# A change to a kernel

A Trainium2 kernel in raw Bass. Each change is traced through the code before it is run; then its result is given, and at the end why.

## The inputs

The reference program's inputs, by name, type and shape:

~~~text
x: float32 [32, 56, 128]
ctx_1024: float32 [32, 1500, 128]
L0_attn_Wq: float32 [128, 128]
L0_attn_Wk: float32 [128, 128]
L0_attn_Wv: float32 [128, 128]
L0_attn_Wa: float32 [128, 16]
L0_attn_Wg: float32 [128, 128]
L0_attn_Wo: float32 [128, 128]
L0_attn_A_log: float32 [16]
L0_attn_dt_bias: float32 [16]
L0_attn_rms_w: float32 [8]
L0_xattn_Wq: float32 [128, 128]
L0_xattn_bq: float32 [128]
L0_xattn_Wk: float32 [128, 128]
L0_xattn_bk: float32 [128]
L0_xattn_Wv: float32 [128, 128]
L0_xattn_bv: float32 [128]
L0_ffn_Wr: float32 [8, 128]
L0_ffn_Wg: float32 [8, 512, 128]
L0_ffn_Wu: float32 [8, 512, 128]
L0_ffn_Wd: float32 [8, 128, 512]
L1_attn_wq: float32 [128, 128]
L1_attn_wk: float32 [128, 128]
L1_attn_wv: float32 [128, 128]
L1_attn_wo: float32 [128, 128]
L1_xattn_Wq: float32 [128, 128]
L1_xattn_bq: float32 [128]
L1_xattn_Wk: float32 [128, 128]
L1_xattn_bk: float32 [128]
L1_xattn_Wv: float32 [128, 128]
L1_xattn_bv: float32 [128]
L1_xattn_Wo: float32 [128, 128]
L1_xattn_bo: float32 [128]
L1_ffn_router_w: float32 [128, 8]
L1_ffn_w1: float32 [8, 128, 512]
L1_ffn_b1: float32 [8, 512]
L1_ffn_w2: float32 [8, 512, 128]
L1_ffn_b2: float32 [8, 128]
L1_ffn_sw1: float32 [128, 512]
L1_ffn_sb1: float32 [512]
L1_ffn_sw2: float32 [512, 128]
L1_ffn_sb2: float32 [128]
~~~

## The kernel

This version passes the check below. Parts that the changes do not touch are left out, as marked.

~~~python
from contextlib import ExitStack
import numpy as np
import concourse.bass as bass
from concourse import mybir
F32 = mybir.dt.float32
F32R = mybir.dt.float32r
ALU = mybir.AluOpType
ACT = mybir.ActivationFunctionType
AX_X = mybir.AxisListType.X
B, L, D = 32, 56, 128
NT = B * L
S = 1500
# ... lines 13 to 310 left out
                            mm = nc.tensor.matmul(g.ps[:, 2 + k, 0:CW], c_["after"], dm[u][:, 8 * k:8 * k + 8, :], start=True, stop=True)
# ... lines 312 to 994 left out
                        q = p - 2
                        p_turned.wait(act, q)
                        pved.wait(act, q - 1)
                        p_copied.inc(nc.scalar.copy(pt[:].rearrange("p (a n) i -> p a (n i)", a=2), g.ps[:, 2:4, :]))
                    if scores:
                        v_out.wait(act, p)
                        pved.wait(act, p - 2)
                        v_copied.inc(nc.scalar.copy(vs[u][:], g.bank(0)[:, 0:2 * D].rearrange("p (k d) -> p k d", k=2)))
                staged(act, PAIRS, slot)
            @block.vector
            def _(dve):
                for u in range(2):
                    nc.vector.memset(pp[u][:], 0.0).then_inc(padded, 1)
                dve.wait_ge(padded, 2)
                give(dve, hidden, peaked, summed, divided, own, reduced)
                def slot(p, u, h, scores, weights, sums):
                    if scores:
                        scored.wait(dve, p)
                        divided.wait(dve, p - 2)
                        hidden.inc(nc.vector.tensor_tensor(ss[u][:].rearrange("p (n h) i -> p n h i", n=2),
                                                           g.ps[:, 4:6, 0:CW].rearrange("p n (h i) -> p n h i", i=L),
                                                           spread(spread(c_["hide"], 1, 8), 1, 2), ALU.add))
                        hidden.wait(dve, p)
                        centred.wait(dve, p - 2)
                        peaked.inc(nc.vector.tensor_reduce(st[:, u, 0, :], ss[u][:], AX_X, ALU.max))
                    if weights:
                        q, a = p - 1, ss[1 - u]
                        exped.wait(dve, q)
                        summed.inc(nc.vector.tensor_reduce(st[:, 1 - u, 1, :], a[:], AX_X, ALU.add))
                        summed.wait(dve, q, 1)
                        summed.inc(nc.vector.reciprocal(st[:, 1 - u, 2, :], st[:, 1 - u, 1, :]))
                        summed.wait(dve, q, 2)
                        p_turned.wait(dve, q - 2)
                        divided.inc(nc.vector.tensor_tensor(pp[1 - u][:, :, 0:L], a[:], spread(st[:, 1 - u, 2, :], 2, L), ALU.mult))
                    if sums:
                        q = p - 2
                        pved.wait(dve, q)
                        reduced.wait(dve, q - 1)
                        mask = c_["head_in_group"].rearrange("p (n v) -> p v n", v=2)
                        for k in range(2):
                            t = nc.vector.tensor_tensor(om[:, k], g.ps[:, 6:8, k * 2 * L:(k + 1) * 2 * L].rearrange("p v (n i) -> p v n i", i=L),
                                                        spread(mask, 3, L), ALU.mult)
                        own.inc(t)
                        own.wait(dve, q)
                        reduced.inc(nc.vector.tensor_reduce(ot[:, bass.ds(q * (2 * L), 2 * L)].rearrange("p (k i) -> p k i", k=2),
                                                            om[:].rearrange("p k v n i -> p k i (v n)"), AX_X, ALU.add))
                staged(dve, PAIRS, slot)
                reduced.wait(dve, PAIRS - 1)
        project_back(g, "roto", g.w["RwoT"][:], ot[:])
def head_attention(g):
    nc, c_ = g.nc, g.c
    scale = DH ** -0.5
    QW = HG * L
    V9 = DH + 1
    PEAKS = 2 * G * 3
    with ExitStack() as ctx:
        sem = lambda n: g.semaphore(f"hat_{n}")
        flow = lambda n, per=1: Flow(sem(n), per)
        sb = lambda n, s, t=F32: ctx.enter_context(nc.sbuf_tensor(f"hat_{n}", s, t))
        ct = [sb(f"ct{u}", [128, S]) for u in range(2)]
        kf, kl = sb("kf", [128, S]), sb("kl", [128, S], F32R)
        kh = [sb(f"kh{u}", [128, S], F32R) for u in range(2)]
        qn = sb("qn", [128, L], F32R)
        qm = [sb(f"qm{u}", [128, HG, L], F32R) for u in range(2)]
        k3 = [sb(f"k3{u}", [128, G, S], F32R) for u in range(2)]
        q3 = [sb(f"q3{u}", [128, G, QW], F32R) for u in range(2)]
        qf, qs = sb("qf", [96, G, L]), sb("qs", [96, G, L], F32R)
        vs = [sb(f"vs{u}", [SW, ST, H, V9]) for u in range(2)]
        pb = [sb(f"pb{k}", [SW, H * L]) for k in range(3)]
        tops, top = sb("tops", [128, 2 * G, 3]), sb("top", [128, 2 * G])
        om, on, rc = sb("om", [128, 3, L]), sb("on", [128, 2, L]), sb("rc", [128, 2, L])
        ot = sb("ot", [128, 2, NT])
        loaded, placed = ([sem(f"{n}{u}") for u in range(2)] for n in ("loaded", "placed"))
        (n_out, n_copied, n_spread, k_full, v_out, v_copied, q_out, q_split, q_spread, peak_out, peaked, topped, top_out, shifted, k_out, k_high, k_low,
         scored, exped, summed, own, picked, sum_out, inverted, normed) = (flow(n, k) for n, k in (
            ("n_out", 1), ("n_copied", 1), ("n_spread", 1), ("k_full", 3),
            ("v_out", 3), ("v_copied", 3), ("q_out", 1), ("q_split", 3), ("q_spread", 1), ("peak_out", PEAKS), ("peaked", PEAKS),
            ("topped", 1), ("top_out", 1), ("shifted", 1), ("k_out", 3), ("k_high", 3), ("k_low", 3),
            ("scored", ST), ("exped", ST), ("summed", ST), ("own", 1), ("picked", 2), ("sum_out", 1), ("inverted", 1), ("normed", 1)))
        projected, filled, added, biased = sem("projected"), sem("filled"), sem("added"), sem("biased")
# ... lines 1075 to 1081 stand in the diff
            @block.sync
            def _(sp):
                def slot(p, u, h, keys, maxima, sums):
                    if keys:
                        v_out.wait(sp, p - 2)
                        k_out.wait(sp, p - 2)
                        sp.dma_start(ct[u][:], g.d["ctxT"][p]).then_inc(loaded[u], 16)
                    if maxima:
                        q = p - 1
                        k_high.wait(sp, q)
                        k_low.wait(sp, q)
                        scored.wait(sp, q - 2)
                        for n, part in enumerate((kh[1 - u], kl, kh[1 - u])):
                            for j in range(G):
                                sp.dma_start(k3[1 - u][32 * n:32 * n + 32, j, :].bitcast(F32), part[32 * j:32 * j + 32, :].bitcast(F32)).then_inc(placed[1 - u], 16)
                staged(sp, B, slot)
            @block.tensor
            def _(pe):
                give(pe, n_out, v_out, q_out, peak_out, top_out, k_out, scored, summed, sum_out)
                pe.wait_ge(filled, 7)
                def sum_weights(q):
                    picked.wait(pe, q)
                    normed.wait(pe, q - 1)
                    nc.tensor.matmul(g.bank(MISC)[:, SUMS:SUMS + L], c_["spread_sum"], on[:, 0, :], start=True, stop=True)
                    sum_out.inc(nc.tensor.matmul(g.bank(MISC)[:, SUMS + L:SUMS + 2 * L], c_["spread_sum4"], on[:, 1, :], start=True, stop=True))
                def peaks(q, u, m0, n):
                    for m in range(m0, m0 + n):
                        peaked.wait(pe, *((q, m - 1) if m >= 2 else (q - 1, PEAKS - 1 + m)))
                        if m == 1:
                            shifted.wait(pe, q - 1)
                        j, r, c = peak_of(m)
                        peak_out.inc(nc.tensor.matmul(g.bank(PK + m % 2)[0:2 * L, 0:SB], qm[1 - u][32 * j:32 * j + 32, 2 * r:2 * r + 2, :],
                                                      kh[1 - u][32 * j:32 * j + 32, c * SB:(c + 1) * SB], start=True, stop=True))
                def weigh(q, u, t):
                    exped.wait(pe, q, t + 1)
                    if t == 0:
                        picked.wait(pe, q - 1)
                        v_copied.wait(pe, q)
                    for n, w in ((0, 3), (3, 1)):
                        for j in range(G):
                            mm = nc.tensor.matmul(g.bank(PV)[32 * j:32 * j + V9 * w, n * L:(n + w) * L],
                                                  vs[u][:, t, HG * j + n:HG * j + n + w, :].rearrange("p h e -> p (h e)"),
                                                  pb[t % 3][:, (HG * j + n) * L:(HG * j + n + w) * L],
                                                  start=(t == 0 and n == 0), stop=(t == ST - 1), skip_group_check=True)
                    summed.inc(mm)
                def slot(p, u, h, keys, maxima, sums):
                    for t in range(ST):
                        if sums:
                            q = p - 2
                            if t == 0:
                                q_spread.wait(pe, q)
                                shifted.wait(pe, q)
                                pe.wait_ge(placed[u], 12 * 16 * h)
                            exped.wait(pe, *((q, t - 1) if t >= 2 else (q - 1, ST - 1 + t)))
                            for j in range(G):
                                mm = nc.tensor.matmul(g.bank(2 * (t % 2) + j // 2)[0:SW, (j % 2) * QW:(j % 2 + 1) * QW],
                                                      k3[u][:, j, t * SW:(t + 1) * SW], q3[u][:, j, :], start=True, stop=True)
                            scored.inc(mm)
                        if maxima:
                            if t == 0:
                                n_spread.wait(pe, p - 1)
                                k_high.wait(pe, p - 1)
                            peaks(p - 1, u, BEFORE[t], min(2, AT[t]))
                        if maxima and 0 <= t - V_AT < 3:
                            n = t - V_AT
                            if n == 0:
                                k_full.wait(pe, p - 1)
                            else:
                                v_copied.wait(pe, p - 1, n)
                            for i in range(4 * n, 4 * n + 4):
                                mm = nc.tensor.matmul(g.bank(MISC)[0:SW, (i % 4) * D:(i % 4 + 1) * D], ct[1 - u][:, i * SW:(i + 1) * SW],
                                                      g.w["HWvT"][:], start=True, stop=True)
                            v_out.inc(mm)
                        if t == Q_AT:
                            if maxima:
                                v_copied.wait(pe, p - 1, 3)
                                for j in range(G):
                                    mm = nc.tensor.matmul(g.bank(MISC)[0:96, j * L:(j + 1) * L], g.w["HWq3"][:, 96 * j:96 * j + 96],
                                                          g.xn[:, bass.ds((p - 1) * L, L)], start=True, stop=True)
                                q_out.inc(mm)
# ... lines 1162 to 1180 left out
                        if maxima:
                            peaks(p - 1, u, BEFORE[t] + min(2, AT[t]), AT[t] - min(2, AT[t]))
# ... lines 1183 to 1575 left out
~~~

## The check

Each version is built for the chip and then run in the instruction-level simulator with its race detector on. The run must end, and the outputs must be finite and agree with the reference within bounds. A version can fail by a data race, a semaphore race, a deadlock, NaN or inf, wrong values, a read of memory that it has not written, or a refusal by the build. The simulator fills memory that was never written with NaN and refuses most reads of bytes that still belong to an earlier tile.

## Change 1, to the kernel above

~~~diff
--- before.py
+++ after.py
@@ -1075,7 +1075,7 @@
         MISC, PV, PK, LAST = 7, 6, 4, 5
         NEXT, SUMS = G * L, G * L + L
         V_AT, Q_AT, K_AT = 1, 5, 7
-        AT = [2, 3, 3, 3, 2, 1, 2, 3, 3, 2, 0, 0]
+        AT = [2, 2, 3, 3, 2, 2, 2, 2, 3, 2, 0, 0]
         BEFORE = [sum(AT[:t]) for t in range(ST)]
         peak_of = lambda m: (m % G, (m // G) % 2, m // (2 * G))
         with nc.Block() as block:
~~~

### Trace

1. The diff has one hunk, which alters one line. `AT` goes from `[2, 3, 3, 3, 2, 1, 2, 3, 3, 2, 0, 0]` to `[2, 2, 3, 3, 2, 2, 2, 2, 3, 2, 0, 0]`. Entries 1, 5 and 7 differ. `BEFORE` is derived from it. Through `peaks` it touches the indices m, banks `PK + m % 2` (4 and 5), and flows `peak_out` and `peaked`, both declared with `PEAKS` per trip.

2. Constants. `PEAKS = 2 * G * 3`. The wait `pe.wait_ge(placed[u], 12 * 16 * h)` counts the DMAs of three parts times G, so G = 4 and `PEAKS` = 24. `peak_of` agrees: m % 4, (m // 4) % 2 and m // 8 give 4 row groups, 2 head pairs and 3 column chunks, m from 0 to 23. `AT` has 12 entries, one per t in `range(ST)`.

3. Sums by hand. Old: 2+3+3+3+2+1+2+3+3+2+0+0 = 24, which matches. New: 2+2+3+3+2+2+2+2+3+2+0+0 = 23. New `BEFORE` is 0, 2, 4, 7, 10, 12, 14, 16, 18, 21, 23, 23.

4. Does the split into two calls make up the difference? The first is `peaks(p - 1, u, BEFORE[t], min(2, AT[t]))`; the second is `peaks(p - 1, u, BEFORE[t] + min(2, AT[t]), AT[t] - min(2, AT[t]))`. Together they issue exactly `AT[t]` matmuls. At t = 0: m 0, 1. At t = 5: m 12, 13. At t = 8: m 18, 19, then 20. At t = 9: m 21, 22. At t = 10 and 11: none. So m = 23, which is j = 3, r = 1, c = 2, is never issued. Each trip raises `peak_out` 23 times where its flow counts 24.

5. Are the indices that are issued still sound? They run 0 to 22 without gap or repeat, and banks alternate 4, 5. Within a trip `peaked.wait(pe, q, m - 1)` for m >= 2 asks that peak m - 2, the earlier user of the same bank, has been reduced. That closes reuse of the bank inside one trip; entries 1, 5 and 7 merely move some matmuls between turns.

6. Who depends on m = 23? The vector body of this function is left out. The declared counts show what it must deliver: `peaked` and `peak_out` each have 24 per trip, `topped` one, and `tops` is `[128, 2 * G, 3]`, 8 by 3 columns. `topped` condenses these into `top`, then `top_out` and `shifted` follow. First case: the vector side still runs 24 peaks. Its last wait for trip 0 needs `peak_out` at 24, and PE has given 23.

7. Could the next trip's first peak supply the missing count? Its own wait is `(q - 1, PEAKS - 1 + m)`, that is 23 at m = 0, which 23 reductions satisfy. But in the slot where trip 1's peaks run, `sums` is on with q = p - 2 = 0, and the code at t = 0 puts `shifted.wait(pe, q)` before `peaks`. Shifting trip 0 needs its finished maxima, which need peak 23. The vector queue waits for PE, and PE waits for the shift behind it. The Trainium skill's page on PSUM says that MATMULs start and complete in program order and that the VectorE queue is strict FIFO, so neither can step past.

8. Second case: the vector side also walks `AT` and reduces only 23. Then `peaked` stops at 23 in trip 0. In trip 1, `peaks` with m = 1 executes `peaked.wait(pe, 0, 24)`, while a vector wait for trip 1's first peak would ask for 25 on `peak_out` and PE has issued 24. Again both stop. Sooner still, a full-trip wait on `peaked` before the reduction of `tops` would stall at 23 of 24. Without such a wait, the unwritten column of `tops` would be read first; the left-out lines decide that.

9. Other places. The V and Q blocks use `V_AT` and `Q_AT`, untouched, and bank 7; their `v_copied` waits are independent of `AT`. No buffer grows and no operand shape changes, so legality and space are unaffected.

10. Weighing. The certain fault is one peak short in every trip, 23 against 24. On the printed lines it ends in PE waiting on `shifted` or `peaked` for counts that cannot arrive. A read of an unwritten `tops` column is possible only if the unseen vector code follows `AT` and does not wait for the full count. The forecast is a deadlock in the first trips.

Verdict before the run: it deadlocks (chance of passing: 2 in 100).

### Result

The version deadlocked.

~~~text
DeadlockException: Deadlock detected!
simulate(): machine quiescent with 10 timeline(s) still parked — deadlock:
  Core 0: DVE waits for PE, PE waits for DVE.
  The program has branches, so an instruction said to be still to come may never run.
  Core 0: DVE is stuck at I-8950 (TensorReduce, kernel.py:1314): hat_peak_out (Sem113) is 71 and must be >= 72. PE I-6501 (Matmult, kernel.py:1113) would add 1, but comes 8 instructions after I-6489, where PE is stuck; 114 more instructions would add to it.
  Core 0: PE is stuck at I-6489 (Matmult, kernel.py:1179): hat_topped (Sem115) is 2 and must be >= 3. DVE I-8953 (TensorReduce, kernel.py:1319) would add 1, but comes 2 instructions after I-8950, where DVE is stuck; 5 more instructions would add to it.
  Core 0: ACT is stuck at I-8237 (EventSemaphore, just before kernel.py:1206): hat_scored (Sem121) is 24 and must be >= 25. PE I-6497 (Matmult, kernel.py:1137) would add 1, but comes 6 instructions after I-6489, where PE is stuck; 71 more instructions would add to it.
  Core 0: PL is stuck at I-8709 (EventSemaphore, just before kernel.py:1238): hat_q_split (Sem111) is 9 and must be >= 11. ACT I-8262 (TensorCopy, kernel.py:1217) would add 1, but comes 16 instructions after I-8237, where ACT is stuck; 14 more instructions would add to it.
  Core 0: SP is stuck at I-6272 (EventSemaphore, just before kernel.py:1088): hat_v_out (Sem108) is 9 and must be >= 12. PE I-6518 (Matmult, kernel.py:1152) would add 1, but comes 20 instructions after I-6489, where
~~~

## Trying a fix

Step 4 found it: m = 23 is never issued. If `give` seeds two trips, `hat_peak_out` 71 is 48 + 23, and DVE needs 72; PE's wait for `hat_topped` 3 needs that reduction. Restoring only entry 7 to 3 supplies it; entries 1 and 5 stay changed.

~~~diff
--- before.py
+++ after.py
@@ -1076,5 +1076,5 @@
         NEXT, SUMS = G * L, G * L + L
         V_AT, Q_AT, K_AT = 1, 5, 7
-        AT = [2, 2, 3, 3, 2, 2, 2, 2, 3, 2, 0, 0]
+        AT = [2, 2, 3, 3, 2, 2, 2, 3, 3, 2, 0, 0]
         BEFORE = [sum(AT[:t]) for t in range(ST)]
         peak_of = lambda m: (m % G, (m // G) % 2, m // (2 * G))
~~~

The entries now sum to 24, so m runs from 0 to 23 and every trip fills `peak_out`. `BEFORE` is 0, 2, 4, 7, 10, 12, 14, 16, 19, 22, 24, 24, equal to the passing kernel's from t = 6 on, so all peaks still precede t = 10. One peak moves from turn 1 to turn 5. The remaining risk is a left-out engine order tied to the old early turns; that is small, since inside a trip `peaked` guards each peak's reuse of its bank. Chance of passing: 93 in 100.

The patched version passed the check.

The run confirms that the 24th peak per trip was all that was missing; the patched version was not run on a chip. The patch cures the fault and gives up the change's cut at entry 7, one of its three altered entries; restoring entry 1 instead would also sum to 24, but that was not run. That `give` seeds two trips was a guess at left-out lines, as its "If" says, and the pass does not test it.

## Why change 1 failed

The deciding rule is the code's own count per trip: the two `peaks` calls issue exactly `AT[t]` matmuls per turn, so the entries of `AT` must sum to `PEAKS`, 24. Before the change they did, and nothing else in the printed lines enforced it. A chip would hang too (not run): the Trainium skill's page on debugging hangs names unsatisfiable semaphore waits as a cause.

The trace in hindsight. Steps 3 and 4 decided it: the sum 23 and the missing m = 23. Two steps are false in where PE stops. Step 7 has "PE waits for the shift behind it", and step 10 repeats it as "PE waiting on `shifted` or `peaked`"; the message puts PE at a Matmult in a left-out part, waiting on `hat_topped`, before trip 0's first score matmul and the `shifted.wait(pe, q)` in front of it. The DVE half of the cycle, a wait for the full 24, was right.

The result settles the doubt of steps 6, 8 and 10: the vector side does wait for 24, so step 8's second case and the unwritten `tops` column do not arise. Those cases rested on left-out lines, as steps 6 and 10 said.

To carry over. When a schedule list that deals out work per turn is edited, add it up and compare the sum with the per-trip count that the flow's waits use (here `AT` against `PEAKS`).
